# Graph convolutions, multi-head graph attention and gated updates over an adjacency matrix

A Trainium2 kernel in raw Bass, and a series of changes to it. Each change is traced through the code, then its result is given.

The kernel walks the adjacency in `C` = 8 chunks of 512 nodes and `G` = 8 units per chunk, once for each pass `agg0`, `agg1`, `gat`, `edge`, `norm` and `out`; `over_chunks` emits the first chunk apart and loops over the rest. The sync engine loads units into `ring`. In the aggregation passes the scalar and vector engines split each unit into `a_hi` and `a_lo`, and the tensor engine multiplies these by `s_hi` and `s_lo` into PSUM banks; the later passes multiply masks or exponentials instead. Several buffers have two names on one storage, made by `shared` and then `sb`. Everything is ordered by explicit semaphores, and `Steps` counts the dependent instructions of one engine.

## The inputs

The reference program's inputs, by name, type and shape:

~~~text
x: float32 [4096, 128]
adj: float32 [4096, 4096]
L0_gnn_W: float32 [128, 128]
L0_gnn_b: float32 [128]
L1_gnn_W: float32 [128, 128]
L1_gnn_b: float32 [128]
L2_gnn_weight: float32 [128, 128]
L2_gnn_a_l: float32 [128]
L2_gnn_a_r: float32 [128]
L2_gnn_b: float32 [128]
L3_gnn_gat_W: float32 [3, 128, 128]
L3_gnn_gat_a: float32 [3, 256, 1]
L3_gnn_edge_Wih: float32 [384, 128]
L3_gnn_edge_Whh: float32 [384, 128]
L3_gnn_edge_bih: float32 [384]
L3_gnn_edge_bhh: float32 [384]
L3_gnn_node_Wih: float32 [384, 128]
L3_gnn_node_Whh: float32 [384, 128]
L3_gnn_node_bih: float32 [384]
L3_gnn_node_bhh: float32 [384]
~~~

## The kernel

This version passes the check below. Parts that the changes do not touch are left out, as marked.

~~~python
from contextlib import ExitStack
import concourse.bass as bass
from concourse import mybir
from concourse.alu_op_type import AluOpType as ALU
ACT = mybir.ActivationFunctionType
AX = mybir.AxisListType
F32 = mybir.dt.float32
F32R = mybir.dt.float32r
BF16 = mybir.dt.bfloat16
I32 = mybir.dt.int32
P = 128
N = 4096
T = N // P
W = 512
C = N // W
Q = W // P
G = T // Q
UNIT = Q * W
HEADS = 3
EPS = 1e-5
SLOPE = 0.2
LN2 = 0.6931471805599453
WINDOWS = P // (3 * HEADS)
STEP = 120.0
LIFT = 78.0
VCOLS = 3 * HEADS * WINDOWS
ECOLS = 3 * 2 * HEADS + 1
SCORES = 2 * HEADS
RING_OUT = 4
BUFS = 12
GBUFS = 8
WINDOW_MIN = 2.3e-19
ROUND = 12582912.0
LN_STEPS = {"deg": 5, "agg0": 8, "agg1": 8, "gat": 13}
LN_ROOT = {"deg": 3, "agg0": 6, "agg1": 6, "gat": 9}
U_STEPS = 7
EDGE_STEPS = 4
NORM_STEPS, NORM_EXP = 17, 14
PREP_HEAD, PREP_SIGN = 9, 8
CELL_A, CELL_B = 3, 6
CELL_STEPS = 2 * CELL_B + 1
def at(c, step, off, size):
    if isinstance(c, int):
        return slice(step * c + off, step * c + off + size)
    return bass.ds(c * step + off, size)
class Steps:
    def __init__(self, eng, sem, k, c):
        self.eng, self.sem, self.k, self.base, self.n = eng, sem, k, c * k, 0
    def inc(self, instruction):
        self.n += 1
        instruction.then_inc(self.sem, 1)
    def link(self, instruction):
        self.inc(instruction)
        self.eng.wait_ge(self.sem, self.base + self.n)
    def done(self):
        assert self.n == self.k, (self.sem, self.n)
def over_chunks(eng, body):
    body(0, True)
    with eng.Fori(1, C) as c:
        body(c, False)
def build(nc, x_d, rows_d, cols_d, diag_d, w_d, gru_d, col_d, row_d, out_d):
    with ExitStack() as ctx:
        def sb(name, shape, dt=F32):
            return ctx.enter_context(nc.sbuf_tensor(name, shape, dt))
        def sem(name):
            return ctx.enter_context(nc.semaphore(name))
        def shared(name, shape, dt):
            with nc.sbuf_tensor(name, shape, dt) as view:
                return view
        bank = [ctx.enter_context(nc.psum_tensor(f"bank{i}", [P, W], F32)) for i in range(8)]
        a_lo = shared("a_lo", [P, G * UNIT], F32R)
        ring = sb("ring", [P, G * UNIT])
        x = sb("x", [P, N])
        s_hi = shared("s_hi", [P, N], F32R)
        reg1 = sb("reg1", [P, N])
        s_lo = shared("s_lo", [P, N], F32R)
        reg2 = sb("reg2", [P, N])
        reg3 = sb("reg3", [P, N])
        reg4 = sb("reg4", [P, N + W])
        a_hi = shared("a_hi", [P, 8192], F32R)
        work = sb("work", [P, 8192])
        half = sb("half", [P, W])
        outT = sb("outT", [P, W])
        hn = sb("hn", [P, W])
        hT = sb("hT", [P, W])
        wts = sb("wts", [P, 10 * P])
# ... lines 87 to 124 left out
        def gate_w(cell, hidden, gate):
            i = (2 * cell + hidden) * 3 + gate
            return gru[:, i * P:(i + 1) * P]
        rows = reg4[0:1, 0:2 * P]
        degp = reg4[:, 512:512 + 2 * T]
        deg = reg4[:, 1024:1024 + 7 * T]
        gmask = work[:, 0:UNIT].bitcast(BF16)
        gtile = work[:, 2048:2048 + GBUFS * W]
        den_v, den_p = work[:, 6144:6144 + W], work[:, 6656:6656 + W]
        SP, ER = 7168, 7168 + T * ECOLS
        sp_all = work[:, SP:SP + T * ECOLS // 2].bitcast(BF16)
        sm_all = work[:, SP + T * ECOLS // 2:ER].bitcast(BF16)
        eraw = work[:, ER:ER + Q * ECOLS]
        ucut = work[:, ER + Q * ECOLS:ER + Q * ECOLS + 2 * Q * SCORES]
        pmask = work[:, 0:UNIT].bitcast(BF16)
        mmask = work[:, UNIT:2 * UNIT].bitcast(BF16)
        vcut = work[:, 4096:4096 + Q * VCOLS]
        VB = Q * HEADS * WINDOWS
        dsum, dok, dwin, dsel = (work[:, 4608 + i * VB:4608 + (i + 1) * VB] for i in range(4))
        VT = T * HEADS * WINDOWS
        vtmp = [work[:, i * VT:(i + 1) * VT] for i in range(3)]
        tile = work[:, 0:BUFS * W]
        negg = work[:, BUFS * W:(BUFS + HEADS) * W]
        vp = reg3[:, 0:T * VCOLS // 2].bitcast(BF16)
        vm = reg3[:, N // 2:N // 2 + T * VCOLS // 2].bitcast(BF16)
        grows = reg4[0:SCORES, :]
        spare = ring[:, RING_OUT * UNIT:G * UNIT]
        rden = spare[:, 0:HEADS * W]
        nk = spare[:, 3 * W:6 * W]
        nsT, esT = spare[:, 6 * W:7 * W], spare[:, 7 * W:8 * W]
        gr, gz, gn, gt = (spare[:, (8 + i) * W:(9 + i) * W] for i in range(4))
        cell_out = spare[:, 12 * W:13 * W]
        cells = spare[:, 13 * W:14 * W]
        res = spare[:, 14 * W:15 * W]
        slow = spare[:, 15 * W:16 * W]
        nmask = reg3[:, 0:UNIT // 2].bitcast(BF16)
        s_passed = sem("waits_passed")
        s_const, s_xin = sem("constants_loaded"), sem("x_loaded")
        s_rows = [sem(f"row_tile_loaded{i}") for i in range(4)]
        s_unit = [sem(f"unit_loaded{i}") for i in range(G)]
        s_pc, s_dc, s_pw, s_dw = sem("pool_constants"), sem("dve_constants"), sem("weights_made"), sem("weights_kept")
        s_degd, s_dega, s_degs = sem("degree_half_dve"), sem("degree_half_act"), sem("degree_steps")
        s_degr = sem("degree_root")
        NODE = ("deg", "agg0", "agg1", "gat")
        s_ln, s_root, s_hturn, s_hT, s_proj, s_pkeep = (
            {p: sem(f"{p}_{what}") for p in NODE}
# ... lines 171 to 176 left out
        PASSES = ("agg0", "agg1", "gat", "edge", "norm", "out")
# ... lines 178 to 186 left out
        s_ee, s_prep, s_ptop, s_vexp = sem("edge_steps"), sem("prep_steps"), sem("prep_top"), sem("prep_exp")
        s_flag = sem("flag_ready")
        s_ne, s_nexp, s_nturn, s_nrow = sem("norm_steps"), sem("norm_exp"), sem("norm_rows_turned"), sem("norm_rows_kept")
        s_clamp, s_exp, s_y, s_used = sem("out_clamped"), sem("out_exp"), sem("out_weights"), sem("out_tile_used")
        s_slow = sem("out_negative_steps")
        s_gg, s_ggk, s_rr, s_rrk = sem("guards_spread"), sem("guards_kept"), sem("dens_spread"), sem("dens_kept")
        s_nk, s_es, s_esk = sem("out_sums_kept"), sem("edge_support"), sem("edge_support_kept")
        s_gm, s_ga, s_gv = sem("gates_multiplied"), sem("gates_tanh"), sem("gates_steps")
        s_ot, s_res, s_store = sem("out_turned"), sem("out_result"), sem("out_stored")
        def hold(eng):
            eng.sem_inc(s_passed, 1)
        def loaded(p, c, g):
            if p == "out":
                return s_unit[g % RING_OUT], c * 32 + (16 * C * 5 + 16 * (g // RING_OUT + 1))
            return s_unit[g], c * 16 + (16 * C * PASSES.index(p) + 16)
        def ring_at(p, g, off=0, size=UNIT):
            slot = g % RING_OUT if p == "out" else g
            return slice(slot * UNIT + off, slot * UNIT + off + size)
        last_reader = {"agg0": s_mm["agg0"], "agg1": s_mm["agg1"], "gat": s_mask["gat"],
                       "edge": s_mask["edge"], "norm": s_mask["norm"], "out": s_mm["out"]}
        block = ctx.enter_context(nc.Block())
        @block.sync
        def _(sp):
            sp.dma_start(x[:, :].rearrange("p (t f) -> p t f", f=P),
                         x_d.rearrange("(t p) f -> p t f", p=P)).then_inc(s_xin, 16)
            for dst, src in ((wts, w_d), (cols, col_d), (rows, row_d), (gru, gru_d), (diag, diag_d)):
                sp.dma_start(dst[:, :], src).then_inc(s_const, 16)
            for s in range(4):
                sp.dma_start(ring[:, s * N:(s + 1) * N], rows_d[s * P:(s + 1) * P, :]).then_inc(s_rows[s], 16)
            with sp.Fori(1, C) as c:
                for s in range(4):
                    sp.wait_ge(s_degd, c * 4 + (s - 3))
                    sp.wait_ge(s_dega, c * 4 + (s - 3))
                    sp.dma_start(ring[:, s * N:(s + 1) * N], rows_d[at(c, W, s * P, P), :]).then_inc(s_rows[s], 16)
            def load(p, c, g):
                sp.dma_start(ring[:, ring_at(p, g)], cols_d[at(c, G * P, g * P, P), :]).then_inc(loaded(p, 0, g)[0], 16)
            before = None
            for p in PASSES:
                slots = RING_OUT if p == "out" else G
                for g in range(G):
                    if g >= slots:
                        sp.wait_ge(last_reader[p], g - slots + 1)
                    elif before is None:
                        sp.wait_ge(s_degd, T - 3 + g // 2)
                        sp.wait_ge(s_dega, T - 3 + g // 2)
                    else:
                        sp.wait_ge(last_reader[before], G * (C - 1) + g + 1)
                    load(p, 0, g)
                with sp.Fori(1, C) as c:
                    for g in range(G):
                        sp.wait_ge(last_reader[p], c * G + (g - slots + 1))
                        load(p, c, g)
                before = p
        @block.gpsimd
        def _(pool):
            pool.memset(ident[:, :], 0.0).then_inc(s_pc, 1)
            pool.memset(ones[:, :], 1.0).then_inc(s_pc, 1)
            pool.memset(grows[:, N:N + W], 0.0).then_inc(s_pc, 1)
            pool.wait_ge(s_pc, 3)
            pool.affine_select(out=ident[:, :], in_=ident[:, :], compare_op=ALU.not_equal, fill=1.0,
                               base=0, pattern=[[-1, P]], channel_multiplier=1).then_inc(s_pc, 1)
            def gat_body(c, first):
                if not first:
                    pool.wait_ge(s_gden, c)
                for g in range(G):
                    for q in range(1, Q):
                        m = g * Q + q
                        y = gtile[:, (m % GBUFS) * W:(m % GBUFS + 1) * W]
                        pool.wait_ge(s_gy, c * T + (m + 1))
                        if m == 1:
                            hold(pool)
                            pool.tensor_copy(den_p, y).then_inc(s_gdp, 1)
                        else:
                            pool.wait_ge(s_gdp, c * (T - G) + (g * (Q - 1) + q - 1))
                            pool.tensor_tensor(den_p, den_p, y, ALU.add).then_inc(s_gdp, 1)
            over_chunks(pool, gat_body)
            pool.wait_ge(s_flag, 1)
            negative = pool.value_load(flag[0:1, 0:1], min_val=0, max_val=1)
            def out_body(c, first):
                pool.wait_ge(s_ggk, c + 1)
                for m in range(T * HEADS):
                    t, k = m // HEADS, m % HEADS
                    if m >= BUFS or not first:
                        pool.wait_ge(s_used, c * (T * HEADS) + (m + 1 - BUFS))
                        hold(pool)
                    pool.tensor_scalar(tile[:, (m % BUFS) * W:(m % BUFS + 1) * W], negg[:, k * W:(k + 1) * W],
                                       neg_e[:, t * HEADS + k:t * HEADS + k + 1], -3.0e38,
                                       ALU.min, ALU.max).then_inc(s_clamp, 1)
            with pool.If(negative == 0):
                over_chunks(pool, out_body)
        @block.scalar
        def _(act):
            def root(p, c):
                act.wait_ge(s_ln[p], c * LN_STEPS[p] + LN_ROOT[p])
                act.activation(rstd[:, Q:2 * Q], rstd[:, 0:Q], ACT.Sqrt).then_inc(s_root[p], 1)
            def keep_hT(p, c, first, func):
                act.wait_ge(s_hturn[p], c + 1)
                if not first:
                    act.wait_ge(s_proj[p], c)
                elif p != "deg":
                    act.wait_ge(s_proj[NODE[NODE.index(p) - 1]], C)
                act.activation(hT[:, :], bank[3][:, :], func).then_inc(s_hT[p], 1)
# ... lines 289 to 298 left out
            def deg_body(c, first):
                for s in range(4):
                    act.wait_ge(s_rows[s], c * 16 + 16)
                    if s or not first:
                        act.wait_ge(s_dega, c * 4 + s)
                    act.activation(work[:, 0:N // 2], ring[:, s * N + N // 2:(s + 1) * N], ACT.Copy,
                                   accum_out=degp[:, at(c, 2 * Q, 2 * s + 1, 1)]).then_inc(s_dega, 1)
                    if s == 0:
# ... lines 307 to 320 left out
            for p in ("agg0", "agg1"):
                def agg_body(c, first, p=p):
                    for g in range(G):
# ... lines 324 to 334 left out
                        elif g == 0:
                            act.wait_ge(s_dega, T)
                        act.activation(a_hi[:, (g % 4) * UNIT:(g % 4 + 1) * UNIT],
                                       ring[:, ring_at(p, g)], ACT.Copy).then_inc(s_ahi[p], 1)
                        if g == 7:
# ... lines 340 to 361 left out
            def store_hT(c):
                act.wait_ge(s_hturn["gat"], c)
                act.wait_ge(s_proj["agg1"], C)
                act.wait_ge(s_proj["gat"], c - 1)
                act.activation(hT[:, :], bank[3][:, :], ACT.Copy).then_inc(s_hT["gat"], 1)
                act.activation(reg2[:, at(c, W, -W, W)], bank[3][:, :], ACT.Copy).then_inc(s_hall, 1)
            def gat_body(c, first):
                for g in range(G):
# ... lines 370 to 373 left out
                    for q in range(Q):
                        m = g * Q + q
                        b = m % GBUFS
                        if g >= 2 or not first:
                            act.wait_ge(s_gmm, c * T + (m - GBUFS + 1))
                            if q == 0:
                                act.wait_ge(s_gdd, c * G + (g - 1))
                            else:
                                act.wait_ge(s_gdp, c * (T - G) + ((g - 2) * (Q - 1) + q))
                            hold(act)
                        act.activation(gtile[:, b * W:(b + 1) * W], reg4[:, at(c, W, 0, W)], ACT.Exp,
                                       bias=elr[:, 2 * m + 1:2 * m + 2], scale=1 - SLOPE).then_inc(s_gexp, 1)
                    if g == 5:
                        keep_half("gat", c, first)
            over_chunks(act, gat_body)
            root("gat", C - 1)
            store_hT(C)
            def cut(p, c):
                act.wait_ge(s_turn[p], c + 1)
                if p == "edge":
                    act.activation(eraw[:, :], bank[2][:, 0:Q * ECOLS], ACT.Copy).then_inc(s_cut[p], 1)
                else:
                    act.activation(vcut, bank[2][:, 0:Q * VCOLS], ACT.Copy).then_inc(s_cut[p], 1)
            def edge_body(c, first):
                if not first:
                    if not isinstance(c, int):
                        act.wait_ge(s_ee, c * EDGE_STEPS - EDGE_STEPS)
                    cut("edge", c - 1)
                keep_half("edge", c, first, ECOLS)
# ... lines 403 to 408 left out
            def guards(c):
                act.wait_ge(s_ne, c * NORM_STEPS + NORM_EXP)
                act.activation(gd[:, 5 * Q * HEADS:6 * Q * HEADS], gd[:, 4 * Q * HEADS:5 * Q * HEADS],
                               ACT.Exp).then_inc(s_nexp, 1)
            def guard_rows(c):
                act.wait_ge(s_nturn, c + 1)
                act.activation(grows[:, at(c, W, 0, W)], bank[3][0:SCORES, :], ACT.Copy).then_inc(s_nrow, 1)
# ... lines 416 to 429 left out
            SPREAD = (4, 6, 7)
            def keep_guards(c):
                act.wait_ge(s_gg, c + 1)
                act.wait_ge(s_clamp, c * (T * HEADS))
                for k in range(HEADS):
                    last = act.activation(negg[:, k * W:(k + 1) * W], bank[SPREAD[k]][:, :], ACT.Copy)
                last.then_inc(s_ggk, 1)
            def keep_dens(c, first):
                act.wait_ge(s_rr, c + 1)
                if not first:
                    act.wait_ge(s_nk, c)
                for k in range(HEADS):
                    last = act.activation(rden[:, k * W:(k + 1) * W], bank[5 + k][:, :], ACT.Copy)
                last.then_inc(s_rrk, 1)
            def keep_edge_support(c):
                act.wait_ge(s_es, c)
                act.wait_ge(s_gm, c * 2 - 2)
                act.activation(esT, bank[4][:, :], ACT.Copy, scale=1.0 / HEADS).then_inc(s_esk, 1)
            def gates(c, cell):
                act.wait_ge(s_gm, c * 2 + (cell - 1))
                act.wait_ge(s_gv, c * CELL_STEPS + (cell * CELL_B - CELL_STEPS))
                act.activation(gr, bank[5][:, :], ACT.Tanh, bias=gb[:, 4 * cell:4 * cell + 1], scale=0.5)
                act.activation(gz, bank[6][:, :], ACT.Tanh, bias=gb[:, 4 * cell + 1:4 * cell + 2],
                               scale=0.5).then_inc(s_ga, 1)
            def candidate(c, cell):
                act.wait_ge(s_gv, c * CELL_STEPS + (cell * CELL_B - CELL_STEPS + CELL_A))
                act.activation(gn, gt, ACT.Tanh).then_inc(s_ga, 1)
            def store(c):
                act.wait_ge(s_res, c)
                act.dma_start(out_d.rearrange("(t p) f -> p t f", p=P)[:, at(c, Q, -Q, Q), :],
                              res.rearrange("p (t f) -> p t f", f=P)).then_inc(s_store, 16)
# ... lines 461 to 484 left out
            for cell in range(2):
                gates(C, cell)
                candidate(C, cell)
                if cell == 0:
                    keep_edge_support(C)
            store(C)
            act.wait_ge(s_store, 16 * C)
        @block.vector
        def _(dve):
            def spread(ap, n, axis=2):
                shape = [P, ap.shape[1]]
                shape.insert(axis, n)
                return ap.unsqueeze(axis).to_broadcast(shape)
            s = Steps(dve, s_dc, 2, 0)
            for b in range(WINDOWS):
                dve.memset(wconst[:, b:b + 1], STEP * b + LIFT)
                dve.memset(wconst[:, WINDOWS + b:WINDOWS + b + 1], float(WINDOWS - b))
            dve.wait_ge(s_pc, 4)
            dve.tensor_scalar(offdiag[:, :], ident[:, :], -1.0, 1.0, ALU.mult, ALU.add)
            s.inc(dve.tensor_copy(pick[:, :].rearrange("p (r m) -> p r m", r=SCORES),
                                  ident[0:SCORES, 0:SCORES].unsqueeze(2).to_broadcast([SCORES, SCORES, P])))
            dve.wait_ge(s_const, 16 * 5)
# ... lines 507 to 514 left out
            s = Steps(dve, s_dw, 2, 0)
            s.inc(dve.tensor_scalar(gb_v, gb_v, 0.5, None, ALU.mult))
            dve.wait_ge(s_pw, 1)
            dve.tensor_copy(wlr[:, :], bank[7][:, 0:2])
            dve.tensor_copy(wel[:, :], bank[7][:, 0:1].to_broadcast([P, P]))
            dve.tensor_copy(wa[:, :].rearrange("p (h k) -> p h k", h=2),
                            bank[7][:, 2:2 + SCORES].rearrange("p (k h) -> p h k", h=2))
            s.inc(dve.tensor_copy(b2all[:, :], bank[6][:, 0:P]))
            s.done()
            def per_tile(ap):
                return ap.rearrange("p (q f) -> p q f", q=Q)
            def norm_in(s, c):
                for q in range(Q):
                    last = dve.bn_stats(stats[:, q * 6:(q + 1) * 6], x[:, at(c, W, q * P, P)])
                s.link(last)
                hold(dve)
                for q in range(Q):
                    last = dve.bn_aggr(mv[:, q * 2:(q + 1) * 2], stats[:, q * 6:(q + 1) * 6])
                s.link(last)
                s.inc(dve.tensor_scalar(rstd[:, 0:Q], mv[:, 1:2 * Q:2], EPS, None, ALU.add))
            def norm_out(s, p, c, cc):
                dve.wait_ge(s_root[p], cc)
                s.link(dve.reciprocal(rstd[:, 2 * Q:3 * Q], rstd[:, Q:2 * Q]))
                for q in range(Q):
                    last = dve.tensor_scalar(hn[:, q * P:(q + 1) * P], x[:, at(c, W, q * P, P)],
                                             mv[:, 2 * q:2 * q + 1], rstd[:, 2 * Q + q:2 * Q + q + 1],
                                             ALU.subtract, ALU.mult)
                return last
            dve.wait_ge(s_xin, 16)
            def deg_body(c, first):
                s = Steps(dve, s_ln["deg"], LN_STEPS["deg"], c)
                for t in range(4):
                    if t == 0:
                        norm_in(s, c)
                    if t == 1:
                        if not first:
                            dve.wait_ge(s_hturn["deg"], c)
                        s.inc(norm_out(s, "deg", c, c + 1))
                        s.done()
                    dve.wait_ge(s_rows[t], c * 16 + 16)
# ... lines 555 to 565 left out
            dve.tensor_scalar(deg[:, 2 * T:3 * T], deg[:, 0:T], 1.0e-30, None, ALU.max)
            s.inc(dve.scalar_tensor_tensor(deg[:, T:2 * T], deg[:, 0:T], 0.0, deg[:, 0:T], ALU.is_equal, ALU.add))
            dve.wait_ge(s_degr, 1)
            s.link(dve.reciprocal(deg[:, 5 * T:7 * T], deg[:, 3 * T:5 * T]))
# ... lines 570 to 572 left out
            def scale(p, g):
                s = Steps(dve, s_scale[p], 3, g)
                dinv = (dinv0 if p == "agg0" else dinv1)[:, g * Q:(g + 1) * Q]
                if p == "agg0":
                    src = reg3[:, g * W:(g + 1) * W]
                else:
                    dve.wait_ge(s_bnturn, g + 1)
                    src = bank[2][:, :]
                s.link(dve.tensor_tensor(per_tile(hn[:, :]), per_tile(src), spread(dinv, P), ALU.mult))
                s.link(dve.tensor_copy(s_hi[:, g * W:(g + 1) * W], hn[:, :]))
                s.link(dve.tensor_tensor(s_lo[:, g * W:(g + 1) * W], hn[:, :],
                                        s_hi[:, g * W:(g + 1) * W].bitcast(F32), ALU.subtract))
                s.done()
            def bn_norm(g):
                if g:
                    dve.wait_ge(s_bnturn, g)
                dve.tensor_scalar(outT[:, :], reg3[:, g * W:(g + 1) * W], bnmv[:, 0:1], bnmv[:, 5:6],
                                  ALU.subtract, ALU.mult).then_inc(s_bnnorm, 1)
            def take_sum(p, c, first, m=P):
                if p == "gat":
                    dve.wait_ge(s_gmm, c * T)
                else:
                    dve.wait_ge(s_mm[p], c * G)
                dve.wait_ge(s_half[p], c)
                if first:
                    if p == "agg1":
                        dve.wait_ge(s_bnturn, C)
                else:
                    dve.wait_ge(s_turn[p], c - 1)
                dve.tensor_tensor(outT[0:m, :], bank[1][0:m, :], half[0:m, :], ALU.add).then_inc(s_sum[p], 1)
            def agg_nodes_in(p, c, s):
                dinv = dinv0 if p == "agg0" else dinv1
                dve.wait_ge(s_turn[p], c)
                dve.wait_ge(s_hturn[p], c - 1)
                s.link(dve.tensor_tensor(hn[:, :], bank[2][:, :], s_hi[:, at(c, W, -W, W)].bitcast(F32), ALU.add))
                s.link(dve.tensor_tensor(hn[:, :], hn[:, :], s_lo[:, at(c, W, -W, W)].bitcast(F32), ALU.add))
                for q in range(Q):
                    xq = x[:, at(c, W, q * P - W, P)]
                    last = dve.scalar_tensor_tensor(xq, hn[:, q * P:(q + 1) * P], dinv[:, at(c, Q, q - Q, 1)],
                                                    xq, ALU.mult, ALU.add)
                s.link(last)
                norm_in(s, c - 1)
            def agg_project(p, c):
                if p == "agg0":
                    dve.wait_ge(s_pkeep[p], c)
                    dve.bn_stats(bnst[:, at(c, 6, -6, 6)], reg3[:, at(c, W, -W, W)]).then_inc(s_bnstat, 1)
                else:
                    dve.wait_ge(s_proj[p], c)
                    dve.tensor_copy(elr[:, at(c, 2 * Q, -2 * Q, 2 * Q)], bank[6][:, 0:2 * Q]).then_inc(s_pkeep[p], 1)
            for p in ("agg0", "agg1"):
                if p == "agg1":
                    s = Steps(dve, s_bn, 4, 0)
                    dve.wait_ge(s_bnstat, C)
                    s.link(dve.bn_aggr(bnmv[:, 0:2], bnst[:, :]))
                    s.inc(dve.tensor_scalar(bnmv[:, 2:3], bnmv[:, 1:2], float(N) / (N - 1), None, ALU.mult))
                    dve.wait_ge(s_bnroot, 1)
                    s.link(dve.tensor_scalar(bnmv[:, 4:5], bnmv[:, 3:4], 1.0e-6, None, ALU.add))
# ... lines 630 to 632 left out
                def agg_body(c, first, p=p):
                    if not first:
                        take_sum(p, c, isinstance(c, int) and c == 1)
                        s = Steps(dve, s_ln[p], LN_STEPS[p], c - 1)
                    for g in range(G):
                        if first:
                            if p == "agg1" and g + 1 < G:
                                bn_norm(g + 1)
                            scale(p, g)
                        dve.wait_ge(s_ahi[p], c * G + (g + 1))
                        dve.tensor_tensor(a_lo[:, ring_at(p, g)], ring[:, ring_at(p, g)],
                                          a_hi[:, (g % 4) * UNIT:(g % 4 + 1) * UNIT].bitcast(F32),
                                          ALU.subtract).then_inc(s_alo[p], 1)
                        if not first and g == 1:
                            agg_nodes_in(p, c, s)
                        if not first and g == 2:
                            s.inc(norm_out(s, p, c - 1, c))
                            s.done()
                        if not first and g == 6:
                            agg_project(p, c)
                over_chunks(dve, agg_body)
                take_sum(p, C, False)
                s = Steps(dve, s_ln[p], LN_STEPS[p], C - 1)
                agg_nodes_in(p, C, s)
                s.inc(norm_out(s, p, C - 1, C))
                s.done()
                agg_project(p, C)
# ... lines 660 to 680 left out
            def gat_nodes_out(c, s):
                dve.wait_ge(s_hturn["gat"], c - 1)
                s.link(norm_out(s, "gat", c - 1, c))
                s.link(dve.tensor_scalar(hn[:, :], hn[:, :], 0.0, None, ALU.max))
                s.inc(dve.tensor_copy(reg1[:, at(c, W, -W, W)], hn[:, :]))
                s.done()
            def gat_project(c):
                s = Steps(dve, s_pkeep["gat"], U_STEPS, c - 1)
                HS = Q * SCORES
# ... lines 690 to 706 left out
            def gat_body(c, first):
# ... lines 708 to 710 left out
                for g in range(G):
                    dve.wait_ge(*loaded("gat", c, g))
                    mask = gmask[:, (g % 2) * UNIT:(g % 2 + 1) * UNIT]
                    dve.tensor_scalar(mask, ring[:, ring_at("gat", g)], 0.0, None,
                                      ALU.not_equal).then_inc(s_mask["gat"], 1)
# ... lines 716 to 743 left out
            def clear_diagonal(p, c, g):
                def clear():
                    for q in range(Q):
                        z = ring[:, ring_at(p, g, q * W + q * P, P)]
                        last = dve.tensor_tensor(z, z, offdiag[:, :], ALU.mult)
                    last.then_inc(s_fix[p], 1)
                    dve.wait_ge(s_fix[p], g + 1)
                if isinstance(c, int):
                    if c == g:
                        clear()
                else:
                    hold(dve)
                    with dve.If(c == g):
                        clear()
            def masks(p, c, g, first):
                dve.wait_ge(*loaded(p, c, g))
                clear_diagonal(p, c, g)
                if g >= 2 or not first:
                    dve.wait_ge(s_mm[p], c * G + (g - 1))
                elif p == "edge":
                    dve.wait_ge(s_gdp, (T - G) * C)
                    dve.wait_ge(s_gmm, T * C)
                    dve.wait_ge(s_gden, C)
                src, dst = ring[:, ring_at(p, g)], slice((g % 2) * UNIT, (g % 2 + 1) * UNIT)
                dve.tensor_scalar(pmask[:, dst], src, 0.0, None, ALU.is_gt)
                dve.tensor_scalar(mmask[:, dst], src, 0.0, None, ALU.is_lt).then_inc(s_mask[p], 1)
            def edge_nodes(c):
                s = Steps(dve, s_ee, EDGE_STEPS, c - 1)
                dve.wait_ge(s_cut["edge"], c)
                ev = eraw[:, :].rearrange("p (t e) -> p t e", e=ECOLS)
                es = esum[:, :].rearrange("p (t e) -> p t e", e=SCORES)
                s.link(dve.tensor_tensor(es, ev[:, :, 2 * SCORES:3 * SCORES], ev[:, :, SCORES:2 * SCORES], ALU.add))
                s.link(dve.tensor_tensor(es, es, ev[:, :, 0:SCORES], ALU.add))
                ec = e6[:, at(c, Q * SCORES, -Q * SCORES, Q * SCORES)]
                s.link(dve.scalar_tensor_tensor(ec, esum[:, :], SLOPE, esum[:, :], ALU.mult, ALU.max))
                ec = ec.rearrange("p (t e) -> p t e", e=SCORES)
                nec, dec = (a[:, at(c, Q * HEADS, -Q * HEADS, Q * HEADS)].rearrange("p (t e) -> p t e", e=HEADS)
                            for a in (neg_e, d_e))
                dve.tensor_scalar(nec, ec[:, :, 0:HEADS], -1.0, None, ALU.mult)
                dve.tensor_tensor(dec, ec[:, :, HEADS:SCORES], ec[:, :, 0:HEADS], ALU.subtract)
                s.inc(dve.tensor_copy(cnt[:, at(c, Q, -Q, Q)].unsqueeze(2), ev[:, :, ECOLS - 1:ECOLS]))
                s.done()
            def edge_body(c, first):
                if not first:
                    take_sum("edge", c, False, ECOLS)
                for g in range(G):
                    masks("edge", c, g, first)
                    if not first and g == 3:
                        edge_nodes(c)
# ... lines 793 to 797 left out
            dve.tensor_reduce(top[:, 0:HEADS], e6[:, :].rearrange("p (t h k) -> p k t h", h=2, k=HEADS),
                              AX.XY, ALU.max)
            s.inc(dve.tensor_reduce(top[:, HEADS:HEADS + 1], cnt[:, :], AX.X, ALU.max))
            dve.wait_ge(s_ptop, 1)
            H4 = HEADS + 1
            s.link(dve.tensor_reduce(top[0:H4, 4:5], bank[2][0:H4, 0:P], AX.X, ALU.max))
            s.inc(dve.tensor_scalar(top[0:H4, 8:8 + H4], ident[0:H4, 0:H4], top[0:H4, 4:5], None, ALU.mult))
            dve.wait_ge(s_ptop, 2)
            dve.tensor_scalar(flag[0:1, 0:1], bank[3][0:1, HEADS:H4], 0.0, None, ALU.is_gt).then_inc(s_flag, 1)
            s.link(dve.tensor_scalar(top[:, 12:12 + HEADS], bank[3][:, 0:HEADS], ROUND, None, ALU.add))
            s.link(dve.tensor_scalar(c0[:, 0:HEADS], top[:, 12:12 + HEADS], ROUND, 1.0, ALU.subtract, ALU.add))
            s.link(dve.tensor_scalar(c0[:, HEADS:2 * HEADS], c0[:, 0:HEADS], -1.0, None, ALU.mult))
            s.link(dve.tensor_scalar(c0[:, 2 * HEADS:3 * HEADS], c0[:, 0:HEADS], -(STEP * WINDOWS + LIFT), None, ALU.add))
# ... lines 811 to 816 left out
            KW = HEADS * WINDOWS
# ... lines 818 to 838 left out
                def g_at(i):
                    return gd[:, i * Q * HEADS:(i + 1) * Q * HEADS]
                def win(a):
                    return a.rearrange("p (n b) -> p n b", b=WINDOWS)
# ... lines 843 to 862 left out
                def g_at(i):
                    return gd[:, i * Q * HEADS:(i + 1) * Q * HEADS]
# ... lines 865 to 917 left out
            def result(c):
                dve.wait_ge(s_ot, c)
                dve.wait_ge(s_store, c * 16 - 16)
                for q in range(Q):
                    last = dve.scalar_tensor_tensor(res[:, q * P:(q + 1) * P], bank[5][:, q * P:(q + 1) * P],
                                                    diag[:, at(c, Q, q - Q, 1)], x[:, at(c, W, q * P - W, P)],
                                                    ALU.mult, ALU.add)
                last.then_inc(s_res, 1)
            def negative_exponents(c, g, first):
# ... lines 927 to 931 left out
                for m in range(g * Q * HEADS, (g + 1) * Q * HEADS):
# ... lines 933 to 938 left out
                    dve.tensor_scalar(tile[:, (m % BUFS) * W:(m % BUFS + 1) * W], slow,
                                      neg_e[:, t * HEADS + k:t * HEADS + k + 1], None,
                                      ALU.min).then_inc(s_clamp, 1)
            def out_body(c, first, negatives):
# ... lines 943 to 973 left out
                over_chunks(dve, lambda c, first: out_body(c, first, True))
            take_chunk(C)
            s = Steps(dve, s_gv, CELL_STEPS, C - 1)
            for cell in range(2):
                cell_in(C, cell, s)
                cell_out_steps(C, cell, s)
            result(C)
        @block.tensor
        def _(pe):
            def turn(dst, src, m=P):
                for q in range(Q):
                    last = pe.transpose(dst[:, q * m:(q + 1) * m], src[0:m, q * P:(q + 1) * P], ident[0:m, 0:m])
                return last
            pe.wait_ge(s_const, 16 * 5)
            pe.wait_ge(s_pc, 4)
            pe.matmul(bank[6][:, 0:P], ones[0:1, :], rows[0:1, P:2 * P], start=True, stop=True)
            pe.matmul(bank[7][:, 0:2], w2t, cols[:, 1:3], start=True, stop=True)
            for k in range(HEADS):
                last = pe.matmul(bank[7][:, 2 + 2 * k:4 + 2 * k], gat_wt[k], cols[:, 3 + 2 * k:5 + 2 * k],
                                 start=True, stop=True)
            last.then_inc(s_pw, 1)
            def turn_h(p, c):
# ... lines 996 to 1000 left out
                if p == "gat":
                    pe.wait_ge(s_hall, c - 1) if not (isinstance(c, int) and c == 1) else None
                turn(bank[3], hn).then_inc(s_hturn[p], 1)
            def project(p, c):
                pe.wait_ge(s_hT[p], c)
# ... lines 1006 to 1035 left out
            def deg_body(c, first):
                turn_h("deg", c + 1)
                project("deg", c + 1)
            pe.wait_ge(s_ln["deg"], LN_STEPS["deg"])
            turn(bank[3], hn).then_inc(s_hturn["deg"], 1)
            project("deg", 1)
            with pe.Fori(2, C + 1) as c:
                turn_h("deg", c)
                project("deg", c)
            def turn_sum(p, c, m=P):
                pe.wait_ge(s_sum[p], c)
                if p in ("edge", "norm"):
                    if not (isinstance(c, int) and c == 1):
                        pe.wait_ge(s_cut[p], c - 1)
                    else:
                        pe.wait_ge(s_ln["gat"], C * LN_STEPS["gat"])
                else:
                    pe.wait_ge(s_ln[p], (c - 1) * LN_STEPS[p])
                hold(pe)
                turn(bank[2], outT, m).then_inc(s_turn[p], 1)
            def accumulator(p, c, first, g):
                if g == 0:
                    if not first:
                        pe.wait_ge(s_half[p], c)
                    elif p != "agg0":
                        pe.wait_ge(s_half[PASSES[PASSES.index(p) - 1]], C)
                if g == G // 2:
                    if not first:
                        pe.wait_ge(s_sum[p], c)
                    elif p != "agg0":
                        pe.wait_ge(s_sum[PASSES[PASSES.index(p) - 1]], C)
                return bank[g // (G // 2)]
            def limits(g, q):
                return (g % (G // 2) == 0 and q == 0), (g % (G // 2) == G // 2 - 1 and q == Q - 1)
            for p in ("agg0", "agg1"):
# ... lines 1071 to 1077 left out
                def agg_body(c, first, p=p):
                    for g in range(G):
# ... lines 1080 to 1087 left out
                        for q in range(Q):
                            t = g * Q + q
                            begin, end = limits(g, q)
                            hi = a_hi[:, (g % 4) * UNIT + q * W:(g % 4) * UNIT + (q + 1) * W]
                            lo = a_lo[:, ring_at(p, g, q * W, W)]
                            sh, sl = s_hi[:, t * P:(t + 1) * P], s_lo[:, t * P:(t + 1) * P]
                            pe.matmul(acc[:, :], sh, hi, start=begin, stop=False)
                            pe.matmul(acc[:, :], sh, lo, start=False, stop=False)
# ... lines 1096 to 1140 left out
                def body(c, first):
                    for g in range(G):
                        acc = accumulator(p, c, first, g)
                        pe.wait_ge(s_mask[p], c * G + (g + 1))
                        for q in range(Q):
                            t = g * Q + q
                            begin, end = limits(g, q)
                            o = (g % 2) * UNIT + q * W
                            pe.matmul(acc[0:m, :], plus[:, t * m:(t + 1) * m], pmask[:, o:o + W],
                                      start=begin, stop=False)
                            last = pe.matmul(acc[0:m, :], minus[:, t * m:(t + 1) * m], mmask[:, o:o + W],
                                             start=False, stop=end)
                        last.then_inc(s_mm[p], 1)
                        if not first:
                            if g == 0:
                                turn_sum(p, c, m)
                            extra(c, g)
# ... lines 1158 to 1179 left out
            def spread_rows(c, first_row, banks):
                for k in range(HEADS):
                    r = first_row + k
                    last = pe.matmul(bank[banks[k]][:, :], pick[:, r * P:(r + 1) * P], grows[:, at(c, W, 0, W)],
                                     start=True, stop=True)
                return last
# ... lines 1186 to 1192 left out
            def edge_gates(c):
                pe.wait_ge(s_nk, c)
                pe.wait_ge(s_ggk, c + 1)
                pe.wait_ge(s_res, c - 1)
                gates(c, 0, nsT)
            def heads(c):
                pe.wait_ge(s_gv, c * CELL_STEPS + (CELL_A - CELL_STEPS))
                for k in range(HEADS):
                    last = pe.matmul(bank[4][:, :], gat_w[k], nk[:, k * W:(k + 1) * W],
                                     start=(k == 0), stop=(k == HEADS - 1))
                last.then_inc(s_es, 1)
            def spread_dens(c, first):
                if not first:
                    pe.wait_ge(s_gv, c * CELL_STEPS + (CELL_A - CELL_STEPS))
                    pe.wait_ge(s_ga, c * 4 - 3)
                else:
                    pe.wait_ge(s_ggk, 1)
                spread_rows(c, HEADS, (5, 6, 7)).then_inc(s_rr, 1)
            def node_gates(c, last_chunk):
                pe.wait_ge(s_esk, c)
                if not last_chunk:
                    pe.wait_ge(s_rrk, c + 1)
                gates(c, 1, esT)
            def turn_cells(c):
                pe.wait_ge(s_gv, c * CELL_STEPS)
                turn(bank[5], cells).then_inc(s_ot, 1)
            def spread_guards(c, first):
                if not first:
                    pe.wait_ge(s_gv, c * CELL_STEPS + (CELL_B + CELL_A - CELL_STEPS))
                else:
                    pe.wait_ge(s_rrk, 1)
                spread_rows(c + 1, 0, (4, 6, 7)).then_inc(s_gg, 1)
# ... lines 1225 to 1260 left out
def kernel(x, adj, L0_gnn_W, L0_gnn_b, L1_gnn_W, L1_gnn_b, L2_gnn_weight, L2_gnn_a_l, L2_gnn_a_r, L2_gnn_b,
# ... lines 1262 to 1268 left out
    def turned(a):
        return np.asarray(a).T
# ... lines 1271 to 1294 left out
    args = [nc.dram_tensor(name, a.shape, F32, kind="ExternalInput").ap() for name, a in arrays.items()]
    out = nc.dram_tensor("out", (N, P), F32, kind="ExternalOutput").ap()
# ... lines 1297 to 1299 left out
~~~

## The check

Each version is built for the chip and then run in the instruction-level simulator with its race detector on. The run must end, and the outputs must be finite and agree with the reference within bounds. A version can fail by a data race (a PSUM bank conflict among them), a semaphore race, a deadlock, NaN or inf, wrong values, a read of memory that it has not written, or a refusal by the build. The simulator fills memory that was never written with NaN and refuses most reads of bytes that still belong to an earlier tile.

## Change 1, to the kernel above

~~~diff
--- before.py
+++ after.py
@@ -641,7 +641,7 @@
                             scale(p, g)
                         dve.wait_ge(s_ahi[p], c * G + (g + 1))
                         dve.tensor_tensor(a_lo[:, ring_at(p, g)], ring[:, ring_at(p, g)],
-                                          a_hi[:, (g % 4) * UNIT:(g % 4 + 1) * UNIT].bitcast(F32),
+                                          work[:, (g % 4) * UNIT:(g % 4 + 1) * UNIT],
                                           ALU.subtract).then_inc(s_alo[p], 1)
                         if not first and g == 1:
                             agg_nodes_in(p, c, s)
~~~

The change makes the subtraction that writes a_lo in agg_body take its second operand from work, at the same columns, in place of a_hi bitcast to F32. Two things are to be checked: whether those columns of work are the very bytes the scalar engine wrote through a_hi, and whether the simulator accepts a read through work of bytes last written through a_hi.

`shared("a_hi", [P, 8192], F32R)` allocates inside a `with` and returns as the block closes, so its storage is released. The next line, `work = sb("work", [P, 8192])`, asks for the same 8192 × 4 = 32768 bytes per partition and takes that place. The slice `(g % 4) * UNIT:(g % 4 + 1) * UNIT` names 2048 columns at the same offset under either name, so the bytes and their bits are the ones the scalar engine wrote.

The last writer of those columns is `act.activation(a_hi[:, (g % 4) * UNIT:(g % 4 + 1) * UNIT], ...)`. The vector engine waits for it through `s_ahi[p]`, for 1 at `c = 0`, `g = 0`. When the subtraction starts, columns 0 to 2047 therefore belong to `a_hi`, and the operand is now named `work`. The check refuses most reads of bytes that still belong to an earlier tile, and `a_hi` is that tile.

Only the simulator's ownership rule is broken; a chip, which sees an address, would read the right data. The first `a_lo` subtraction of `agg0` is refused.

Verdict: it reads memory that it has not written, or goes out of bounds.

Result: the version read memory that it had not written, or went out of bounds.

~~~text
RuntimeError: Attempt to read data for sbuf tensor work (id: 16) accessed memory that's potentially conflicting with
  - a_hi (line 68, 
~~~

## Change 2, to the kernel above

~~~diff
--- before.py
+++ after.py
@@ -580,8 +580,8 @@
                     src = bank[2][:, :]
                 s.link(dve.tensor_tensor(per_tile(hn[:, :]), per_tile(src), spread(dinv, P), ALU.mult))
                 s.link(dve.tensor_copy(s_hi[:, g * W:(g + 1) * W], hn[:, :]))
-                s.link(dve.tensor_tensor(s_lo[:, g * W:(g + 1) * W], hn[:, :],
-                                        s_hi[:, g * W:(g + 1) * W].bitcast(F32), ALU.subtract))
+                s.inc(dve.tensor_tensor(s_lo[:, g * W:(g + 1) * W], hn[:, :],
+                                        reg1[:, g * W:(g + 1) * W], ALU.subtract))
                 s.done()
             def bn_norm(g):
                 if g:
@@ -604,8 +604,8 @@
                 dinv = dinv0 if p == "agg0" else dinv1
                 dve.wait_ge(s_turn[p], c)
                 dve.wait_ge(s_hturn[p], c - 1)
-                s.link(dve.tensor_tensor(hn[:, :], bank[2][:, :], s_hi[:, at(c, W, -W, W)].bitcast(F32), ALU.add))
-                s.link(dve.tensor_tensor(hn[:, :], hn[:, :], s_lo[:, at(c, W, -W, W)].bitcast(F32), ALU.add))
+                s.link(dve.tensor_tensor(hn[:, :], bank[2][:, :], reg1[:, at(c, W, -W, W)], ALU.add))
+                s.link(dve.tensor_tensor(hn[:, :], hn[:, :], reg2[:, at(c, W, -W, W)], ALU.add))
                 for q in range(Q):
                     xq = x[:, at(c, W, q * P - W, P)]
                     last = dve.scalar_tensor_tensor(xq, hn[:, q * P:(q + 1) * P], dinv[:, at(c, Q, q - Q, 1)],
@@ -641,7 +641,7 @@
                             scale(p, g)
                         dve.wait_ge(s_ahi[p], c * G + (g + 1))
                         dve.tensor_tensor(a_lo[:, ring_at(p, g)], ring[:, ring_at(p, g)],
-                                          a_hi[:, (g % 4) * UNIT:(g % 4 + 1) * UNIT].bitcast(F32),
+                                          work[:, (g % 4) * UNIT:(g % 4 + 1) * UNIT],
                                           ALU.subtract).then_inc(s_alo[p], 1)
                         if not first and g == 1:
                             agg_nodes_in(p, c, s)
~~~

The change reads reg1, reg2 and work where the vector engine read s_hi, s_lo and a_hi bitcast to F32, and drops the wait after the last step of scale. Two things are to be checked: whether reads through reg1, reg2 and work are accepted and return the bytes written through s_hi, s_lo and a_hi, and whether other waits order hn and s_lo after scale.

`s_hi`, `s_lo` and `a_hi` come from `shared`, which releases the storage on return; `reg1`, `reg2` and `work` are allocated right after each, at the same size, on the same bytes. In `scale` at `g = 0` the second step, `dve.tensor_copy(s_hi[:, g * W:(g + 1) * W], hn[:, :])`, writes columns 0 to 511 as `s_hi`, and `s.link` waits for it. The third step then reads those columns as `reg1`. They belong to `s_hi` at that moment, and the check refuses most reads of bytes that still belong to an earlier tile.

The reads through `work` and `reg2` break the same rule, but the first `work` read follows `scale` and the first `reg2` read comes a chunk later. On a chip all three names give the right bytes.

The dropped wait is a second fault. Between the subtraction and the next write of `hn`, at `g = 1` of `agg0`, the only wait is the one on `s_ahi[p]`, raised by a copy that does not touch `hn`. That race needs `g = 1`; the refused read of `reg1` is already at `g = 0`.

Verdict: it reads memory that it has not written, or goes out of bounds.

Result: the version read memory that it had not written, or went out of bounds.

~~~text
RuntimeError: Attempt to read data for sbuf tensor reg1 (id: 10) accessed memory that's potentially conflicting with
  - s_hi (line 68, 
~~~

## Change 3, to the kernel above

~~~diff
--- before.py
+++ after.py
@@ -777,9 +777,7 @@
                 ec = e6[:, at(c, Q * SCORES, -Q * SCORES, Q * SCORES)]
                 s.link(dve.scalar_tensor_tensor(ec, esum[:, :], SLOPE, esum[:, :], ALU.mult, ALU.max))
                 ec = ec.rearrange("p (t e) -> p t e", e=SCORES)
-                nec, dec = (a[:, at(c, Q * HEADS, -Q * HEADS, Q * HEADS)].rearrange("p (t e) -> p t e", e=HEADS)
-                            for a in (neg_e, d_e))
-                dve.tensor_scalar(nec, ec[:, :, 0:HEADS], -1.0, None, ALU.mult)
+                dec = d_e[:, at(c, Q * HEADS, -Q * HEADS, Q * HEADS)].rearrange("p (t e) -> p t e", e=HEADS)
                 dve.tensor_tensor(dec, ec[:, :, HEADS:SCORES], ec[:, :, 0:HEADS], ALU.subtract)
                 s.inc(dve.tensor_copy(cnt[:, at(c, Q, -Q, Q)].unsqueeze(2), ev[:, :, ECOLS - 1:ECOLS]))
                 s.done()
~~~

The change removes from edge_nodes the instruction that writes the negated first HEADS columns of ec into neg_e, and keeps the one that fills d_e. Two things are to be checked: whether the increments of s_ee in edge_nodes equal EDGE_STEPS, and whether every element of neg_e read in out_body and negative_exponents is written with the right value before it is read.

`edge_nodes` opens `Steps(dve, s_ee, EDGE_STEPS, c - 1)`. Its three `s.link` calls and the one `s.inc` on the copy into `cnt` make 4 increments, and `EDGE_STEPS` is 4. The removed `tensor_scalar` carried no increment, so `s.done()` and every count on `s_ee` still hold.

The removed line filled `neg_e` by `at(c, Q * HEADS, -Q * HEADS, Q * HEADS)`, 4 × 3 = 12 columns from column 12(c − 1) for chunk `c`. The call at `c = 1` filled columns 0 to 11. `edge_nodes` now stores into `esum`, `e6`, `d_e` and `cnt`, and leaves those columns of `neg_e` as allocated; no other printed line writes them.

The readers are unchanged. In the gpsimd `out_body` at `m = 0`, `t` and `k` are 0 and `tensor_scalar` takes `neg_e[:, 0:1]` as its scalar. If the flag chooses the other branch, `negative_exponents` takes its scalar from `neg_e[:, t * HEADS + k:t * HEADS + k + 1]` instead. Either way the exponent's per-node term comes from memory that was not written, which the check refuses; a chip would use whatever bytes lie there.

Verdict: it reads memory that it has not written, or goes out of bounds.

Result: the version read memory that it had not written, or went out of bounds.

~~~text
RuntimeError: Attempt to read data for sbuf tensor neg_e (id: 47) accessed memory that's uninitialized
~~~

## Change 4, to the kernel above

~~~diff
--- before.py
+++ after.py
@@ -194,7 +194,7 @@
         s_gm, s_ga, s_gv = sem("gates_multiplied"), sem("gates_tanh"), sem("gates_steps")
         s_ot, s_res, s_store = sem("out_turned"), sem("out_result"), sem("out_stored")
         def hold(eng):
-            eng.sem_inc(s_passed, 1)
+            eng.wait_ge(s_pc, 4)
         def loaded(p, c, g):
             if p == "out":
                 return s_unit[g % RING_OUT], c * 32 + (16 * C * 5 + 16 * (g // RING_OUT + 1))
~~~

The change makes hold issue a wait for s_pc to reach 4 in place of an increment of s_passed. Two things are to be checked: whether s_pc reaches 4 without needing progress from any engine that stands in hold, and whether the build and the race detector accept a wait between the waits before each hold and the instruction after it.

The gpsimd block starts with three `memset` calls, each with `.then_inc(s_pc, 1)`, waits for 3, and issues `affine_select` with the fourth increment. Nothing there waits on another engine, and both gpsimd holds, in `gat_body` and `out_body`, come later in its stream. So `s_pc` reaches 4 by gpsimd's own work. The vector and tensor engines already wait for 4 near their start; the scalar engine's hold in `gat_body` needs only the same count.

At each hold the earlier waits stay in place and in order, and one more is added. In `turn_sum` the transposes follow waits on `s_sum[p]`, one further semaphore and `s_pc`. The kernel already has such rows: `take_sum` places three waits before its `tensor_tensor` when `first` is false. A wait in front of control flow occurs too, since `clear` ends its `dve.If` body with `dve.wait_ge(s_fix[p], g + 1)`. The Trainium skill's VectorE page lists a wait beside a semaphore op as handled by the sequencer alone. The added wait is met, no printed line waits on `s_passed`, every ordering edge remains, and no engine is left waiting.

Verdict: it passes the check.

Result: the version passed the check.

## Change 5, to the kernel above

~~~diff
--- before.py
+++ after.py
@@ -54,6 +54,8 @@
         self.eng.wait_ge(self.sem, self.base + self.n)
     def done(self):
         assert self.n == self.k, (self.sem, self.n)
+def hold(eng, count):
+    eng.reg_add(count, count, 1)
 def over_chunks(eng, body):
     body(0, True)
     with eng.Fori(1, C) as c:
@@ -158,7 +160,6 @@
         res = spare[:, 14 * W:15 * W]
         slow = spare[:, 15 * W:16 * W]
         nmask = reg3[:, 0:UNIT // 2].bitcast(BF16)
-        s_passed = sem("waits_passed")
         s_const, s_xin = sem("constants_loaded"), sem("x_loaded")
         s_rows = [sem(f"row_tile_loaded{i}") for i in range(4)]
         s_unit = [sem(f"unit_loaded{i}") for i in range(G)]
@@ -193,8 +194,6 @@
         s_nk, s_es, s_esk = sem("out_sums_kept"), sem("edge_support"), sem("edge_support_kept")
         s_gm, s_ga, s_gv = sem("gates_multiplied"), sem("gates_tanh"), sem("gates_steps")
         s_ot, s_res, s_store = sem("out_turned"), sem("out_result"), sem("out_stored")
-        def hold(eng):
-            eng.sem_inc(s_passed, 1)
         def loaded(p, c, g):
             if p == "out":
                 return s_unit[g % RING_OUT], c * 32 + (16 * C * 5 + 16 * (g // RING_OUT + 1))
@@ -239,6 +238,8 @@
                 before = p
         @block.gpsimd
         def _(pool):
+            held = pool.alloc_register("pool_held")
+            pool.reg_mov(held, 0)
             pool.memset(ident[:, :], 0.0).then_inc(s_pc, 1)
             pool.memset(ones[:, :], 1.0).then_inc(s_pc, 1)
             pool.memset(grows[:, N:N + W], 0.0).then_inc(s_pc, 1)
@@ -254,7 +255,7 @@
                         y = gtile[:, (m % GBUFS) * W:(m % GBUFS + 1) * W]
                         pool.wait_ge(s_gy, c * T + (m + 1))
                         if m == 1:
-                            hold(pool)
+                            hold(pool, held)
                             pool.tensor_copy(den_p, y).then_inc(s_gdp, 1)
                         else:
                             pool.wait_ge(s_gdp, c * (T - G) + (g * (Q - 1) + q - 1))
@@ -268,7 +269,7 @@
                     t, k = m // HEADS, m % HEADS
                     if m >= BUFS or not first:
                         pool.wait_ge(s_used, c * (T * HEADS) + (m + 1 - BUFS))
-                        hold(pool)
+                        hold(pool, held)
                     pool.tensor_scalar(tile[:, (m % BUFS) * W:(m % BUFS + 1) * W], negg[:, k * W:(k + 1) * W],
                                        neg_e[:, t * HEADS + k:t * HEADS + k + 1], -3.0e38,
                                        ALU.min, ALU.max).then_inc(s_clamp, 1)
@@ -276,6 +277,8 @@
                 over_chunks(pool, out_body)
         @block.scalar
         def _(act):
+            held = act.alloc_register("act_held")
+            act.reg_mov(held, 0)
             def root(p, c):
                 act.wait_ge(s_ln[p], c * LN_STEPS[p] + LN_ROOT[p])
                 act.activation(rstd[:, Q:2 * Q], rstd[:, 0:Q], ACT.Sqrt).then_inc(s_root[p], 1)
@@ -380,7 +383,7 @@
                                 act.wait_ge(s_gdd, c * G + (g - 1))
                             else:
                                 act.wait_ge(s_gdp, c * (T - G) + ((g - 2) * (Q - 1) + q))
-                            hold(act)
+                            hold(act, held)
                         act.activation(gtile[:, b * W:(b + 1) * W], reg4[:, at(c, W, 0, W)], ACT.Exp,
                                        bias=elr[:, 2 * m + 1:2 * m + 2], scale=1 - SLOPE).then_inc(s_gexp, 1)
                     if g == 5:
@@ -491,6 +494,8 @@
             act.wait_ge(s_store, 16 * C)
         @block.vector
         def _(dve):
+            held = dve.alloc_register("dve_held")
+            dve.reg_mov(held, 0)
             def spread(ap, n, axis=2):
                 shape = [P, ap.shape[1]]
                 shape.insert(axis, n)
@@ -527,7 +532,7 @@
                 for q in range(Q):
                     last = dve.bn_stats(stats[:, q * 6:(q + 1) * 6], x[:, at(c, W, q * P, P)])
                 s.link(last)
-                hold(dve)
+                hold(dve, held)
                 for q in range(Q):
                     last = dve.bn_aggr(mv[:, q * 2:(q + 1) * 2], stats[:, q * 6:(q + 1) * 6])
                 s.link(last)
@@ -752,7 +757,7 @@
                     if c == g:
                         clear()
                 else:
-                    hold(dve)
+                    hold(dve, held)
                     with dve.If(c == g):
                         clear()
             def masks(p, c, g, first):
@@ -980,6 +985,8 @@
             result(C)
         @block.tensor
         def _(pe):
+            held = pe.alloc_register("pe_held")
+            pe.reg_mov(held, 0)
             def turn(dst, src, m=P):
                 for q in range(Q):
                     last = pe.transpose(dst[:, q * m:(q + 1) * m], src[0:m, q * P:(q + 1) * P], ident[0:m, 0:m])
@@ -1051,7 +1058,7 @@
                         pe.wait_ge(s_ln["gat"], C * LN_STEPS["gat"])
                 else:
                     pe.wait_ge(s_ln[p], (c - 1) * LN_STEPS[p])
-                hold(pe)
+                hold(pe, held)
                 turn(bank[2], outT, m).then_inc(s_turn[p], 1)
             def accumulator(p, c, first, g):
                 if g == 0:
~~~

The change removes the semaphore s_passed and makes hold add 1 to a register that each of four engines allocates and clears at its start. Two things are to be checked: whether the build and the race detector accept reg_add between the preceding waits and the next instruction, and whether each engine's held register is valid at every hold, inside Fori and If bodies included.

`eng.sem_inc(s_passed, 1)` becomes `eng.reg_add(count, count, 1)` on the same engine at the same position. The Trainium skill's VectorE page names a semaphore op and a register op together as instructions that the sequencer handles alone. The waits before a hold, such as those on `s_gmm` and `s_gdp` in the scalar `gat_body`, still stand ahead of one sequencer instruction, and the `activation` still follows it. No data wait moves, so the detector has the same edges.

The four blocks run `alloc_register` and `reg_mov(held, 0)` as their first lines, outside any `Fori` or `If`. The six printed holds, two on gpsimd, one on scalar, two on vector and one on tensor, each pass the `held` of the block that encloses the helper, so no engine touches another's register. In a `Fori` body the addition repeats each trip: gpsimd reaches 8 in `gat_body` and 8 × 96 − 12 = 756 more in `out_body`. The sum feeds no address, count or branch in these helpers, so data and order are unchanged.

Verdict: it passes the check.

Result: the version passed the check.
